# A change to a kernel

A Trainium2 kernel in Tile for eight cores. Each change is traced through the code before it is run; then its result is given, and at the end why.

## The inputs

From the reference program:

~~~python
kernel_name = 'mk_xattn_ffn_d1_seqx_r2_0ffeea'
~~~

The reference program's inputs, by name, type and shape, before any split over the cores:

~~~text
x: bfloat16 [4, 1024, 512]
ctx_1024: bfloat16 [4, 1024, 512]
L0_xattn_Wq: bfloat16 [512, 512]
L0_xattn_Wk: bfloat16 [512, 512]
L0_xattn_Wv: bfloat16 [512, 512]
L0_xattn_bv: bfloat16 [512]
L0_xattn_Wo: bfloat16 [512, 512]
L0_xattn_bo: bfloat16 [512]
L0_ffn_controller: bfloat16 [512, 32, 4]
L0_ffn_f1: bfloat16 [512, 32, 4, 32]
L0_ffn_bias: bfloat16 [32, 4, 32]
L0_ffn_f2: bfloat16 [32, 4, 32, 512]
~~~

## The kernel

This version passes the check below.

~~~python
from collections import deque
import numpy as np
import ml_dtypes
import concourse.bass as bass
from concourse import mybir
from concourse.kernels.custom_comms.operand import get_peer_info
from concourse.libnrt import PhysicalAddress
from concourse.replica_groups import logical_to_physical_core_id
FP32 = mybir.dt.float32
BF16 = mybir.dt.bfloat16
ACT = mybir.ActivationFunctionType
ALU = mybir.AluOpType
AX = mybir.AxisListType
ENG = mybir.EngineType
SCALE = float(1.0 / np.sqrt(32.0))
EPS = 1e-5
DEN_MIN = 1e-15
DEN_MAX = 1e15
GROUPS = [list(range(8))]
C_BM = 0
C_REP = C_BM + 128
C_GM = C_REP + 1024
C_IND = C_GM + 256
C_ONE = C_IND + 1024
C_TIE = C_ONE + 128
C_BD = C_TIE + 256
C_E0 = C_BD
C_END = C_E0 + 128
def input_shard_spec():
    pair = ("core_a", "core_b")
    return {
        "x": (pair, None, None),
        "ctx_1024": (pair, None, None),
        "L0_xattn_Wk": ("hbm", None),
        "L0_xattn_Wv": ("hbm", None),
        "L0_xattn_bv": ("hbm",),
    }
def _const_table():
    c = np.zeros((128, C_END), np.float32)
    p = np.arange(128)[:, None]
    r = np.arange(128)[None]
    c[:, C_BM:C_REP] = (p // 32) == (r % 32) // 8
    for q in range(8):
        c[:, C_REP + 128 * q : C_REP + 128 * (q + 1)] = p == 16 * q + 4 * (r // 32) + (r % 32) // 8
    t = np.arange(256)[None]
    c[:, C_GM:C_IND] = (p % 8) == (t // 32)
    cc = np.arange(512)[None]
    for b in range(2):
        c[:, C_IND + 512 * b : C_IND + 512 * (b + 1)] = p == 16 * b + cc // 32
    c[:, C_ONE:C_TIE] = 1.0
    c[0, C_TIE:C_BD] = np.tile(np.linspace(0.0, 1e-6, 32, dtype=np.float32), 8)
    c[0, C_E0:C_END] = 1.0
    return c.astype(ml_dtypes.bfloat16)
def _mask_table():
    m = np.zeros((2, 128, 2, 2, 64), np.float32)
    c = np.arange(64)
    for h in range(2):
        s = 64 * (c // 32) + 32 * h + c % 32
        m[h] = (np.arange(128)[:, None] < s[None])[:, None, None]
        m[h, 0, 1, 0, 0] = 1.0
    return m.reshape(256, 256).astype(ml_dtypes.bfloat16)
def _causal_table():
    p = np.arange(128)
    t = np.arange(1024)
    m = np.zeros((2, 128, 4, 1024), np.float32)
    for h in range(2):
        for T in range(4):
            row = 256 * T + 64 * (p // 32) + 32 * h + p % 32
            m[h, :, T] = np.where(t[None] < row[:, None], 0.0, -1e30)
    m[0, 0, 0, 0] = 0.0
    return m.reshape(256, 4096).astype(ml_dtypes.bfloat16)
def kernel(tc, ins, outs):
    nc = tc.nc
    x, ctx, out = ins["x"], ins["ctx_1024"], outs[0]
    h = nc.sync.partition_id() % 2
    consts = nc.inline_tensor(_const_table(), name="own_consts")
    eye = nc.inline_tensor(np.eye(128).astype(ml_dtypes.bfloat16), name="own_eye")
    bounce = nc.dram_tensor("own_bounce", [128, 8, 512], BF16)
    causal = nc.inline_tensor(_causal_table(), name="own_causal")
    masks = nc.inline_tensor(_mask_table(), name="own_masks")
    with (
        tc.sbuf_pool(name="w", bufs=1) as wp,
        tc.sbuf_pool(name="work", bufs=2) as kp,
        tc.psum_pool(name="ps", bufs=1) as pp,
    ):
        clock = {"t": 0.0, "mm": 0}
        def mm_tile(dt=FP32):
            clock["mm"] += 1
            return pp.tile([128, 512], dt, name="mm", tag="mm", bufs=3)
        ident = wp.tile([128, 128], BF16, name="ident")
        cst = wp.tile([128, C_END], BF16, name="cst")
        msk = wp.tile([128, 2, 2, 64], BF16, name="msk")
        x_sb = wp.tile([128, 4, 512], BF16, name="x_sb")
        every = [wp.tile([128, 8, 512], BF16, name="every%d" % u) for u in range(2)]
        wkT = wp.tile([128, 4, 256], BF16, name="wkT")
        wvT = wp.tile([128, 4, 256], BF16, name="wvT")
        wqT = wp.tile([128, 4, 512], BF16, name="wqT")
        woT = wp.tile([128, 4, 512], BF16, name="woT")
        ctxT = wp.tile([128, 4, 1024], BF16, name="ctxT", tag="C")
        xv = x[0].rearrange("(T j two r) d -> j two r T d", T=4, j=4, two=2, r=32)
        wq = ins["L0_xattn_Wq"]
        wo = ins["L0_xattn_Wo"]
        bv = wp.tile([128, 256], BF16, name="bv")
        bo = wp.tile([128, 512], BF16, name="bo")
        ctl = wp.tile([128, 4, 128], BF16, name="ctl")
        bia = wp.tile([128, 128], BF16, name="bia")
        hs = nc.scalar.partition_id() % 2
        for j in range(3):
            nc.scalar.dma_start(out=x_sb[32 * j : 32 * j + 32], in_=xv[j, bass.ds(hs, 1)].rearrange("o r T d -> (o r) T d"))
        nc.sync.dma_start_transpose(out=ctxT[:, :, 0:512], in_=ctx[0, 0:512, :])
        nc.sync.dma_start_transpose(out=wkT[:], in_=ins["L0_xattn_Wk"][:, :])
        nc.sync.dma_start_transpose(out=wqT[:, :, 0:256], in_=wq[bass.ds(h * 256, 256), :])
        nc.sync.dma_start_transpose(out=wvT[:], in_=ins["L0_xattn_Wv"][:, :])
        nc.sync.dma_start_transpose(out=ctxT[:, :, 512:1024], in_=ctx[0, 512:1024, :])
        nc.sync.dma_start_transpose(out=wqT[:, :, 256:512], in_=wq[bass.ds((1 - h) * 256, 256), :])
        nc.sync.dma_start_transpose(out=woT[:, 0:2], in_=wo[:, bass.ds(h * 256, 256)])
        nc.sync.dma_start_transpose(out=woT[:, 2:4], in_=wo[:, bass.ds((1 - h) * 256, 256)])
        nc.scalar.preload_act_table_set("natural_log_exp_and_others")
        f1 = wp.tile([128, 4, 4096], BF16, name="f1")
        f2 = wp.tile([128, 32, 512], BF16, name="f2")
        f1v = ins["L0_ffn_f1"].rearrange("(k p) e s f -> p k (e s f)", p=128)
        f2v = ins["L0_ffn_f2"].rearrange("e s f d -> (s f) e d")
        eps_t = wp.tile([128, 1], FP32, name="eps_t")
        nc.vector.memset(eps_t[:], EPS)
        xn = wp.tile([128, 4, 512], BF16, name="xn", tag="D")
        xnT = wp.tile([128, 4, 512], BF16, name="xnT", tag="E")
        QT = wp.tile([128, 4, 512], BF16, name="QT")
        KTs = [wp.tile([128, 2, 2, 512], BF16, name="KT%d" % i) for i in range(2)]
        Vs = [wp.tile([128, 8, 8, 33], BF16, name="V%d" % i) for i in range(2)]
        attnT = wp.tile([128, 4, 512], BF16, name="attnT")
        x1 = wp.tile([128, 4, 512], FP32, name="x1")
        xb = wp.tile([128, 2, 512], FP32, name="xb")
        recs = wp.tile([128, 2, 4, 2, 4], FP32, name="recs")
        x2 = wp.tile([128, 4, 512], BF16, name="x2", tag="D")
        x2T = wp.tile([128, 4, 512], BF16, name="x2T", tag="E")
        yout = wp.tile([128, 4, 512], BF16, name="yout")
        state = {"evac": 0}
        def evac(out_ap, in_ap, eng=None):
            if eng is None:
                state["evac"] += 1
                eng = "v" if state["evac"] % 2 else "s"
            if eng == "v":
                nc.vector.tensor_copy(out=out_ap, in_=in_ap)
            else:
                nc.scalar.copy(out=out_ap, in_=in_ap)
        def transpose8(dst, c0, srcs, eng=None):
            n = len(srcs)
            clock["mm"] += 1
            ps = pp.tile([128, 1024], BF16, name="mm", tag="mm", bufs=3)
            for i, src in enumerate(srcs):
                for k in range(4):
                    nc.tensor.transpose(ps[:, 512 * i + 128 * k : 512 * i + 128 * k + 128], src[:, 128 * k : 128 * k + 128], ident[:])
            evac(
                dst[:, :, c0 : c0 + 128 * n].rearrange("p k (i c) -> p i k c", i=n),
                ps[:, 0 : 512 * n].rearrange("p (i k c) -> p i k c", i=n, k=4), eng,
            )
        def ln_stats(src, Ts):
            n = len(Ts)
            mv = kp.tile([128, n, 2], FP32, name="mv%d" % n)
            for i, T in enumerate(Ts):
                st = kp.tile([128, 6], FP32, name="st", bufs=4)
                nc.vector.bn_stats(out=st[:], in_=src[:, T])
                nc.vector.bn_aggr(out=mv[:, i], in_=st[:])
            rs = kp.tile([128, n], FP32, name="rs%d" % n)
            nc.scalar.activation(out=rs[:], in_=mv[:, :, 1], func=ACT.Ln, bias=eps_t[:])
            nc.scalar.activation(out=rs[:], in_=rs[:], func=ACT.Exp, scale=-0.5)
            return mv, rs
        def ln_apply(dst, src, Ts, mv, rs):
            for i, T in enumerate(Ts):
                nc.vector.tensor_scalar(
                    out=dst[:, T], in0=src[:, T], scalar1=mv[:, i, 0:1], scalar2=rs[:, i : i + 1],
                    op0=ALU.subtract, op1=ALU.mult,
                )
        def blocks(src2d):
            return [src2d[:, 128 * k : 128 * k + 128] for k in range(4)]
        def q_proj(m, half, eng="v"):
            ps = mm_tile()
            c = slice(256 * half, 256 * half + 256)
            for k in range(4):
                nc.tensor.matmul(ps[:, 0:256], lhsT=wqT[:, k, 128 * m : 128 * m + 128], rhs=xnT[:, k, c], start=k == 0, stop=k == 3)
            evac(QT[:, m, c], ps[:, 0:256], eng)
            yield 0.55, 0.0, False
        def k_proj(m, c, eng=None):
            ps = mm_tile()
            for k in range(4):
                nc.tensor.matmul(
                    ps[:], lhsT=wkT[:, k, 128 * m : 128 * m + 128], rhs=ctxT[:, k, 512 * c : 512 * c + 512],
                    start=k == 0, stop=k == 3,
                )
                if k == 1:
                    yield 0.55, 0.0, True
            evac(KTs[0][:, c, m], ps[:], eng)
            yield 0.55, 0.0, False
        def v_proj(t2):
            ps = mm_tile()
            for u in range(2):
                t = 2 * t2 + u
                for k in range(4):
                    nc.tensor.matmul(
                        ps[:, 256 * u : 256 * u + 256], lhsT=ctxT[:, k, 128 * t : 128 * t + 128], rhs=wvT[:, k],
                        start=k == 0 and u == 0, stop=k == 3, skip_group_check=True,
                    )
                if u == 0:
                    yield 0.6, 0.0, True
            nc.vector.tensor_tensor(
                out=Vs[0][:, 2 * t2 : 2 * t2 + 2, :, 0:32],
                in0=ps[:].rearrange("p (u a c) -> p u a c", u=2, a=8),
                in1=bv[:].rearrange("p (a c) -> p a c", a=8).unsqueeze(1).broadcast_to([128, 2, 8, 32]), op=ALU.add,
            )
            yield 0.6, 0.0, False
        def unit_qk(m, half, tp):
            base = 256 * half
            off = max(0, 128 * tp - base)
            KT = KTs[m // 2]
            s = [pp.tile([128, 2, 2, 256], FP32, name="s", tag="s", bufs=2) for _ in range(2)]
            for u in range(2):
                for hd in range(4):
                    r = 32 * hd
                    t = 2 * tp + u
                    nc.tensor.matmul(
                        s[hd // 2][:, hd % 2, u, off:256],
                        lhsT=KT[r : r + 32, t // 4, m % 2, 128 * (t % 4) : 128 * (t % 4) + 128],
                        rhs=QT[r : r + 32, m, base + off : base + 256],
                        start=True, stop=True, tile_position=(r, 0),
                    )
            return s
        def unit_exp(m, half, tp, hp, s, pt):
            off = max(0, 128 * tp - 256 * half)
            hs = slice(2 * hp, 2 * hp + 2)
            nc.scalar.activation(out=pt[:, hs, :, off:256], in_=s[:, :, :, off:256], func=ACT.Exp, scale=SCALE)
        def unit_mask(m, half, tp, pt):
            off = 128 * tp - 256 * half
            if off < 0:
                return
            nc.gpsimd.memset(pt[:, :, 1, off : off + 64], 0.0)
            for u in range(2):
                c = off + 64 * u
                nc.gpsimd.tensor_tensor(
                    out=pt[:, :, u, c : c + 64], in0=pt[:, :, u, c : c + 64],
                    in1=msk[:, 1 if tp == 0 else 0, u].unsqueeze(1).broadcast_to([128, 4, 64]), op=ALU.mult,
                )
        def unit_pv(m, half, tp, pt, pv):
            off = max(0, 128 * tp - 256 * half)
            V = Vs[m // 2]
            nt = 2 * half + 2
            for u in range(2):
                t = 2 * tp + u
                for sb in range(off // 128, 2):
                    for a in range(4):
                        nc.tensor.matmul(
                            pv[:, sb, a], lhsT=pt[:, a, u, 128 * sb : 128 * sb + 128], rhs=V[:, t, 4 * (m % 2) + a, :],
                            start=(t == 0 and sb == 0 and a == 0), stop=(u == 1 and tp == min(nt - 1, 2 * half + sb)), skip_group_check=True,
                        )
        def unit_norm(m, half, pv):
            rec = recs[:, half, m]
            nc.vector.reciprocal(out=rec, in_=pv[:, :, :, 32])
            at = kp.tile([128, 2, 128], BF16, name="at")
            nc.vector.tensor_tensor(
                out=at[:].rearrange("p b (a c) -> p b a c", a=4), in0=pv[:, :, :, 0:32],
                in1=rec.unsqueeze(3).broadcast_to([128, 2, 4, 32]), op=ALU.mult,
            )
            return at
        def unit_out(m, half, at):
            ps = mm_tile(BF16)
            for sb in range(2):
                nc.tensor.transpose(ps[:, 128 * sb : 128 * sb + 128], at[:, sb], ident[:])
            evac(attnT[:, m, 256 * half : 256 * half + 256], ps[:, 0:256], "v")
        class Stream:
            def __init__(self, gen):
                self.gen, self.ready, self.hold, self.done = gen, 0.0, None, False
            def step(self):
                before = clock["mm"]
                r = next(self.gen, None)
                if r is None:
                    self.done = True
                    self.hold = None
                    return
                clock["t"] = max(clock["t"], self.ready) + r[0]
                self.ready = clock["t"] + r[1]
                if not r[2]:
                    self.hold = None
                elif self.hold is None:
                    self.hold = before
        def settle(streams, n, but=None):
            for st in streams:
                while st is not but and st.hold is not None and clock["mm"] + n - st.hold > 3:
                    st.step()
        def run_filler(streams, until, heat=False):
            while clock["t"] < until:
                for st in streams:
                    if not st.done and st.ready <= clock["t"] + 0.05:
                        settle(streams, 2, st)
                        st.step()
                        break
                else:
                    if heat:
                        settle(streams, 1)
                        ps = mm_tile()
                        while clock["t"] < until:
                            nc.tensor.matmul(ps[:], lhsT=warm[:, 0:128], rhs=warm[:], start=True, stop=True)
                            clock["t"] += 0.27
                    return
        def attention(units, dues, streams, after):
            pend = deque()
            pv = {}
            late = deque()
            act = 0.0
            def flush():
                m, half, tp, pt = pend.popleft()
                if tp == 0:
                    pv[m, half] = pp.tile([128, 2, 4, 33], FP32, name="pv", tag="pv", bufs=1)
                unit_pv(m, half, tp, pt, pv[m, half])
                clock["t"] += 0.3
                if tp == 2 * half + 1:
                    late.append((m, half, unit_norm(m, half, pv.pop((m, half)))))
                    after(m, half)
            for i, (m, half, tp) in enumerate(units):
                while dues and dues[0][0] <= i:
                    st = dues.popleft()[1]
                    while not st.done:
                        settle(streams, 1, st)
                        st.step()
                pt = kp.tile([128, 4, 2, 256], BF16, name="pt", bufs=3)
                s = unit_qk(m, half, tp)
                for hp in range(2):
                    unit_exp(m, half, tp, hp, s[hp], pt)
                unit_mask(m, half, tp, pt)
                full = 128 * tp - 256 * half <= 0
                clock["t"] = max(clock["t"], act) + 0.4
                act = clock["t"] + (2.05 if full else 1.2)
                if late:
                    settle(streams, 1)
                    unit_out(*late.popleft())
                    clock["t"] += 0.2
                if len(pend) > 1:
                    flush()
                pend.append((m, half, tp, pt))
                print(i, clock, act, len(dues))
                run_filler([st for _, st in dues] + streams, act - 0.3, True)
            while pend or late:
                out = late.popleft() if late else None
                if pend:
                    flush()
                if out:
                    settle(streams, 1)
                    unit_out(*out)
                run_filler(streams, clock["t"] + 0.5)
        flags = wp.tile([128, 8, 16], BF16, name="flags")
        def share_range_check():
            ends = kp.tile([128, 4], FP32, name="ends", bufs=1)
            flat = recs[:].rearrange("p h m b a -> p (h m b a)")
            nc.vector.tensor_reduce(out=ends[:, 0:1], in_=flat, axis=AX.X, op=ALU.min)
            nc.vector.tensor_reduce(out=ends[:, 1:2], in_=flat, axis=AX.X, op=ALU.max)
            nc.vector.tensor_scalar(out=ends[:, 2:3], in0=ends[:, 0:1], scalar1=1.0 / DEN_MAX, scalar2=None, op0=ALU.is_ge)
            nc.vector.tensor_scalar(out=ends[:, 3:4], in0=ends[:, 1:2], scalar1=1.0 / DEN_MIN, scalar2=None, op0=ALU.is_le)
            good = wp.tile([128, 16], BF16, name="good")
            nc.vector.tensor_tensor(
                out=good[:], in0=ends[:, 2:3].broadcast_to([128, 16]), in1=ends[:, 3:4].broadcast_to([128, 16]), op=ALU.mult,
            )
            with tc.collective(replica_groups=GROUPS, shared_outs=[flags[:]], sems=1) as cc:
                cc.remote_dma_broadcast_einops(flags[:], good[:], remote_sem=cc.sems[0], repeat="R p f -> S p R f")
                cc.wait_inc(cc.sems[0], 16, acquire=[flags[:]])
        def rows_in_range():
            worst = kp.tile([128, 1], BF16, name="worst", bufs=1)
            nc.vector.tensor_reduce(out=worst[:], in_=flags[:].rearrange("p r f -> p (r f)"), axis=AX.X, op=ALU.min)
            ps = mm_tile()
            nc.tensor.matmul(ps[:, 0:1], lhsT=cst[:, C_ONE : C_ONE + 128], rhs=worst[:], start=True, stop=True)
            count = kp.tile([128, 1], mybir.dt.int32, name="count", bufs=1)
            nc.vector.tensor_copy(out=count[:], in_=ps[:, 0:1])
            return count
        def attention_with_max():
            with tc.For_i(0, 4, 1) as T:
                rows = bass.ds(T * 128, 128)
                hide = kp.tile([128, 1024], BF16, name="hide", tag="inner", bufs=1)
                nc.sync.dma_start(out=hide[:], in_=causal[bass.ds(h * 128, 128), bass.ds(T * 1024, 1024)])
                qs = kp.tile([128, 4, 128], BF16, name="qs", tag="perm")
                nc.vector.tensor_copy(out=qs[:], in_=QT[:, :, rows])
                for m in range(4):
                    at = kp.tile([128, 128], BF16, name="at")
                    for a in range(4):
                        rr = 32 * a
                        ps = pp.tile([128, 1024], FP32, name="s", tag="s", bufs=2)
                        for c in range(2):
                            nc.tensor.matmul(
                                ps[:, 512 * c : 512 * c + 512], lhsT=qs[rr : rr + 32, m],
                                rhs=KTs[m // 2][rr : rr + 32, c, m % 2],
                                start=True, stop=True, tile_position=(rr, 0),
                            )
                        sc = kp.tile([128, 1024], FP32, name="sc", tag="pt", bufs=3)
                        nc.vector.tensor_tensor(out=sc[:], in0=ps[:], in1=hide[:], op=ALU.add)
                        col = kp.tile([128, 4], FP32, name="col")
                        nc.vector.tensor_reduce(out=col[:, 0:1], in_=sc[:], axis=AX.X, op=ALU.max)
                        nc.vector.tensor_scalar(out=col[:, 1:2], in0=col[:, 0:1], scalar1=-SCALE, scalar2=None, op0=ALU.mult)
                        pr = kp.tile([128, 1024], BF16, name="pr", tag="pt", bufs=3)
                        nc.scalar.activation(out=pr[:], in_=sc[:], func=ACT.Exp, scale=SCALE, bias=col[:, 1:2])
                        nc.vector.tensor_reduce(out=col[:, 2:3], in_=pr[:], axis=AX.X, op=ALU.add)
                        nc.vector.reciprocal(out=col[:, 3:4], in_=col[:, 2:3])
                        pst = pp.tile([128, 1024], BF16, name="mm", tag="mm", bufs=3)
                        for k in range(8):
                            nc.tensor.transpose(pst[:, 128 * k : 128 * k + 128], pr[:, 128 * k : 128 * k + 128], ident[:])
                        prT = kp.tile([128, 1024], BF16, name="prT", tag="pt", bufs=3)
                        nc.vector.tensor_copy(out=prT[:], in_=pst[:])
                        po = pp.tile([128, 32], FP32, name="pv", tag="pv", bufs=1)
                        for k in range(8):
                            nc.tensor.matmul(
                                po[:], lhsT=prT[:, 128 * k : 128 * k + 128], rhs=Vs[m // 2][:, k, 4 * (m % 2) + a, 0:32],
                                start=k == 0, stop=k == 7,
                            )
                        nc.vector.tensor_scalar(out=at[:, rr : rr + 32], in0=po[:], scalar1=col[:, 3:4], scalar2=None, op0=ALU.mult)
                    ps = mm_tile(BF16)
                    nc.tensor.transpose(ps[:, 0:128], at[:], ident[:])
                    nc.vector.tensor_copy(out=attnT[:, m, rows], in_=ps[:, 0:128])
        def ffn_steps(half):
            T0, c0 = 2 * half, 256 * half
            Ts = (T0, T0 + 1)
            engs = ("s", "v") if half else ("v", "v")
            for T in Ts:
                ps = mm_tile()
                if half:
                    nc.tensor.matmul(ps[:], lhsT=ident[:], rhs=x_sb[:, T], start=True, stop=False)
                    nc.tensor.matmul(ps[:], lhsT=cst[:, C_E0:C_END], rhs=bo[:], start=False, stop=False)
                for k in range(4):
                    nc.tensor.matmul(ps[:], lhsT=attnT[:, k, 128 * T : 128 * T + 128], rhs=woT[:, k], start=k == 0 and not half, stop=k == 3)
                    if k == 1:
                        yield 0.6, 0.0, True
                st = kp.tile([128, 6], FP32, name="st", bufs=4)
                if half:
                    nc.vector.bn_stats(out=st[:], in_=ps[:])
                    nc.scalar.copy(out=x1[:, T], in_=ps[:])
                else:
                    nc.vector.tensor_tensor(out=x1[:, T], in0=ps[:], in1=xb[:, T], op=ALU.add)
                    nc.vector.bn_stats(out=st[:], in_=x1[:, T])
                mv = kp.tile([128, 2], FP32, name="mv1")
                nc.vector.bn_aggr(out=mv[:], in_=st[:])
                rs = kp.tile([128, 1], FP32, name="rs1")
                nc.scalar.activation(out=rs[:], in_=mv[:, 1:2], func=ACT.Ln, bias=eps_t[:])
                nc.scalar.activation(out=rs[:], in_=rs[:], func=ACT.Exp, scale=-0.5)
                nc.vector.tensor_scalar(
                    out=x2[:, T], in0=x1[:, T], scalar1=mv[:, 0:1], scalar2=rs[:], op0=ALU.subtract, op1=ALU.mult,
                )
                yield 0.6, (0.0 if T == T0 else 1.2 if half else 4.0), False
            perm = kp.tile([128, 256], BF16, name="perm")
            permT = kp.tile([128, 2, 128], BF16, name="permT", bufs=1)
            def choose(i, n):
                w = 128 * n
                lg = mm_tile()
                for k in range(4):
                    nc.tensor.matmul(
                        lg[:, 0:w], lhsT=ctl[:, k], rhs=x2T[:, k, c0 + 128 * i : c0 + 128 * i + w], start=k == 0, stop=False,
                    )
                nc.tensor.matmul(lg[:, 0:w], lhsT=cst[:, C_ONE : C_ONE + 128], rhs=cst[:, C_TIE : C_TIE + w], start=False, stop=True)
                gmax = kp.tile([128, 8], FP32, name="gmax")
                lgv = lg[:, 0:w].rearrange("p (g t) -> p g t", t=32)
                nc.vector.tensor_reduce(out=gmax[:, 0 : 4 * n], in_=lgv, axis=AX.X, op=ALU.max)
                nc.vector.tensor_tensor(
                    out=perm[:, 128 * i : 128 * i + w].rearrange("p (g t) -> p g t", t=32), in0=lgv,
                    in1=gmax[:, 0 : 4 * n].unsqueeze(2).broadcast_to([128, 4 * n, 32]), op=ALU.is_equal,
                )
            def turn(i, n):
                ps = mm_tile(BF16)
                for u in range(n):
                    nc.tensor.transpose(ps[:, 128 * u : 128 * u + 128], perm[:, 128 * (i + u) : 128 * (i + u) + 128], ident[:])
                nc.vector.tensor_copy(out=permT[:, i : i + n], in_=ps[:, 0 : 128 * n].rearrange("p (u c) -> p u c", u=n))
            if half:
                transpose8(x2T, 128 * T0, [x2[:, T0]], "s")
                yield 0.35, 0.7, False
                choose(0, 1)
                yield 0.6, 0.3, False
                transpose8(x2T, 128 * T0 + 128, [x2[:, T0 + 1]], "s")
                yield 0.35, 0.7, False
                turn(0, 1)
                choose(1, 1)
                yield 0.7, 0.2, False
            else:
                transpose8(x2T, 128 * T0, [x2[:, T] for T in Ts], "v")
                yield 0.6, 1.0, False
                choose(0, 2)
                yield 0.9, 1.8, False
                turn(0, 2)
                yield 0.2, 0.7, False
            pm = wp.tile([128, 8, 256], BF16, name="pm") if half else None
            def combine_matrix(q2):
                ps = mm_tile()
                for v in range(2):
                    q = 2 * q2 + v
                    nc.tensor.matmul(
                        ps[:, 256 * v : 256 * v + 256], lhsT=cst[:, C_REP + 128 * q : C_REP + 128 * q + 128], rhs=perm[:],
                        start=True, stop=True,
                    )
                nc.vector.tensor_tensor(
                    out=pm[:, 2 * q2 : 2 * q2 + 2], in0=ps[:].rearrange("p (v c) -> p v c", v=2),
                    in1=cst[:, C_GM : C_GM + 256].unsqueeze(1).broadcast_to([128, 2, 256]), op=ALU.mult,
                )
            disp = wp.tile([128, 8, 4, 128], BF16, name="disp", tag="C")
            for g in range(0, 8, 2):
                if half:
                    if g == 4:
                        turn(1, 1)
                        combine_matrix(0)
                        combine_matrix(1)
                    big = pp.tile([128, 2, 512], FP32, name="s", tag="s", bufs=2)
                    pss = [big[:, 0], big[:, 1]]
                else:
                    pss = [mm_tile()[:], mm_tile()[:]]
                for k in range(4):
                    for a in range(2):
                        r = 32 * ((g + a) % 4)
                        nc.tensor.matmul(
                            pss[a][:, 128 * k : 128 * k + 128], lhsT=x2[r : r + 32, T0 + g // 4, 128 * k : 128 * k + 128],
                            rhs=permT[r : r + 32, g // 4], start=True, stop=True, tile_position=(r, 0),
                        )
                if half:
                    evac(disp[:, g : g + 2].rearrange("p a k c -> p a (k c)"), big[:], "v" if g == 2 else "s")
                    if g > 2:
                        combine_matrix(g // 2)
                else:
                    for a in range(2):
                        evac(disp[:, g + a].rearrange("p k c -> p (k c)"), pss[a], "v")
                yield 0.5, (0.3 if half else 1.0), False
            inner = kp.tile([128, 32, 32], BF16, name="inner", bufs=1)
            for b in range(2):
                ps = mm_tile()
                for e in range(16):
                    for k in range(4):
                        ee = 16 * b + e
                        nc.tensor.matmul(
                            ps[:, 32 * e : 32 * e + 32], lhsT=f1[:, k, 128 * ee : 128 * ee + 128],
                            rhs=disp[:, :, k, 4 * ee : 4 * ee + 4].rearrange("p g s -> p s g"), start=(e == 0 and k == 0), stop=False, skip_group_check=True,
                        )
                    if e % 4 == 3 and (half == 0 or e == 7):
                        yield 0.35, 0.0, True
                nc.tensor.matmul(ps[:], lhsT=bia[:], rhs=cst[:, C_IND + 512 * b : C_IND + 512 * b + 512], start=False, stop=True, skip_group_check=True)
                nc.vector.scalar_tensor_tensor(
                    out=inner[:, 16 * b : 16 * b + 16].rearrange("p (a e) c -> p a (e c)", a=4),
                    in0=ps[:].rearrange("p (a c) -> p a c", a=4), scalar=0.0,
                    in1=cst[:, C_BM:C_REP].unsqueeze(1).broadcast_to([128, 4, 128]), op0=ALU.max, op1=ALU.mult,
                )
                yield 0.35, (1.3 if b else 0.0), False
            inter = wp.tile([128, 8, 512], BF16, name="inter")
            for q in range(0, 8, 2):
                if half:
                    big = pp.tile([128, 2, 512], FP32, name="s", tag="s", bufs=2)
                    pss = [big[:, 0], big[:, 1]]
                else:
                    pss = [mm_tile()[:], mm_tile()[:]]
                for v in range(2):
                    for a in range(4):
                        e = 4 * (q + v) + a
                        nc.tensor.matmul(
                            pss[v][32 * a : 32 * a + 32], lhsT=inner[:, e], rhs=f2[:, e], start=True, stop=True, tile_position=(0, 32 * a),
                        )
                if half:
                    evac(inter[:, q : q + 2], big[:], "sv"[q // 2 % 2])
                else:
                    for v in range(2):
                        evac(inter[:, q + v], pss[v], "vs"[v])
                    if q % 4:
                        nc.sync.dma_start(
                            out=bounce[:].rearrange("(q c) g d -> (c g) q d", q=8)[:, q - 2 : q + 2], in_=inter[:, q - 2 : q + 2],
                        )
                yield 0.8, 0.5, False
            if not half:
                sets = wp.tile([128, 8, 512], BF16, name="sets")
                for i in range(2):
                    nc.sync.dma_start(out=sets[64 * i : 64 * i + 64], in_=bounce[64 * i : 64 * i + 64])
                yield 0.0, 5.0, False
            for u in range(2):
                ps = mm_tile()
                if half:
                    for q in range(8):
                        nc.tensor.matmul(ps[:], lhsT=pm[:, q, 128 * u : 128 * u + 128], rhs=inter[:, q], start=q == 0, stop=q == 7)
                else:
                    for j in range(4):
                        nc.tensor.matmul(
                            ps[32 * j : 32 * j + 32], lhsT=perm[:, 128 * u + 32 * j : 128 * u + 32 * j + 32], rhs=sets[:, 4 * u + j],
                            start=True, stop=True, tile_position=(0, 32 * j),
                        )
                nc.vector.tensor_tensor(out=yout[:, T0 + u], in0=ps[:], in1=x1[:, T0 + u], op=ALU.add)
                yield 0.5, 0.0, False
        def route(arm, r):
            phys = logical_to_physical_core_id(arm.logical - arm.logical % 8 + r, arm.node_id_4)
            return get_peer_info(arm.pa, PhysicalAddress.from_phys(phys, node_id=arm.node_id_4))
        def pair_exchange(part):
            K = [t[:, part] for t in KTs]
            V = [t[:, 4 * part : 4 * part + 4] for t in Vs]
            with tc.collective(replica_groups=GROUPS, shared_outs=[K[1], V[1]], sems=2, alternate_barrier_sems=True) as cc:
                for arm in tc.SwitchCoreId([ENG.Pool], n=256):
                    to = route(arm, arm.logical % 8 ^ 1)
                    kw = dict(pid=to.peer_pid, routing_id=to.peer_routing_id, dma_engine_mask=to.peer_dma_mask)
                    cc.remote_dma(K[1], K[0], remote_sem=cc.sems[0], **kw)
                    cc.remote_dma(V[1], V[0], remote_sem=cc.sems[1], **kw)
                for k in (2 * part, 2 * part + 1):
                    nc.gpsimd.memset(f1[0:1, k, 0:1], 0.0)
                    nc.sync.dma_start(out=f1[:, k], in_=f1v[:, k])
                for k in range(4 * part):
                    nc.gpsimd.memset(f2[0:1, 8 * k, 0:1], 0.0)
                    nc.sync.dma_start(out=f2[:, 8 * k : 8 * k + 8], in_=f2v[:, 8 * k : 8 * k + 8])
                cc.wait_inc(cc.sems[0], 16, acquire=[K[1]])
                cc.wait_inc(cc.sems[1], 16, acquire=[V[1]])
        ov = out.rearrange("b (T j two r) d -> T j r b two d", T=4, j=4, two=2, r=32)
        def gather(half, clear=False):
            with tc.collective(replica_groups=GROUPS, shared_outs=[e[:] for e in every], sems=2, alternate_barrier_sems=True) as cc:
                for u in range(2):
                    src = yout[:, 2 * half + u]
                    for arm in tc.SwitchCoreId([ENG.Pool], n=256):
                        me = arm.logical % 8
                        if me:
                            to = route(arm, 0)
                            cc.remote_dma(
                                every[u][:, me], src, remote_sem=cc.sems[u],
                                pid=to.peer_pid, routing_id=to.peer_routing_id, dma_engine_mask=to.peer_dma_mask,
                            )
                            if clear:
                                nc.gpsimd.memset(every[u][:], 0.0)
                            continue
                        cc.wait_entry_barrier(synchronizes=[every[u][:]])
                        total = 0
                        for r in range(1, 8):
                            phys = logical_to_physical_core_id(arm.logical + r, arm.node_id_4)
                            frm = PhysicalAddress.from_phys(phys, node_id=arm.node_id_4)
                            total += bin(get_peer_info(frm, arm.pa).peer_dma_mask).count("1")
                        nc.gpsimd.tensor_copy(out=every[u][:, 0], in_=src)
                        cc.wait_inc(cc.sems[u], total, acquire=[every[u][:]])
                    for j in range(4):
                        for w in range(2):
                            (nc.scalar if half and w else nc.sync).dma_start(
                                out=ov[2 * half + u, j, :, :, w],
                                in_=every[u][32 * j : 32 * j + 32].rearrange("p (b two) d -> p b two d", two=2)[:, :, w],
                            )
        with tc.manual_schedule(engines={ENG.PE, ENG.Pool}):
            hp = nc.gpsimd.partition_id() % 2
            nc.gpsimd.dma_start(out=x_sb[96:128], in_=xv[3, bass.ds(hp, 1)].rearrange("o r T d -> (o r) T d"))
            nc.gpsimd.dma_start(out=ident[:], in_=eye[:, :])
            nc.gpsimd.dma_start(out=bo[:], in_=ins["L0_xattn_bo"][:].unsqueeze(0).broadcast_to([128, 512]))
            nc.gpsimd.dma_start(out=bv[:], in_=ins["L0_xattn_bv"][:].unsqueeze(0).broadcast_to([128, 256]))
            nc.gpsimd.dma_start(out=msk[:], in_=masks[bass.ds(hp * 128, 128)].rearrange("p (i a c) -> p i a c", i=2, a=2))
            nc.gpsimd.memset(bia[:], 0.0)
            nc.gpsimd.memset(Vs[0][:, :, :, 32:33], 1.0)
            warm = wp.tile([128, 512], BF16, name="warm")
            nc.vector.memset(warm[:], 0.0)
            ps = mm_tile()
            for _ in range(9):
                nc.tensor.matmul(ps[:], lhsT=warm[:, 0:128], rhs=warm[:], start=True, stop=True)
            def xn_t(T, eng=None):
                transpose8(xnT, 128 * T, [xn[:, T], xn[:, T + 1]], eng)
            def ln(T):
                mv, rs = ln_stats(x_sb, (T, T + 1))
                ln_apply(xn, x_sb, (T, T + 1), mv, rs)
            ln(0)
            for T in range(2):
                nc.gpsimd.tensor_tensor(out=xb[:, T], in0=x_sb[:, T], in1=bo[:], op=ALU.add)
            nc.gpsimd.dma_start(out=cst[:], in_=consts[:, :])
            nc.gpsimd.dma_start(out=ctl[:], in_=ins["L0_ffn_controller"].rearrange("(k p) e s -> p k (e s)", p=128))
            nc.gpsimd.dma_start(out=bia[0:32], in_=ins["L0_ffn_bias"].rearrange("e s f -> e (s f)"))
            def now(gen):
                for _ in gen:
                    pass
            def piece(cost, f, *a):
                f(*a)
                yield cost, 0.0, False
            now(k_proj(0, 0, "s"))
            now(k_proj(1, 0, "s"))
            xn_t(0, "v")
            now(v_proj(0))
            now(q_proj(0, 0, "s"))
            now(v_proj(1))
            dues = deque()
            for due, gen in (
                (1, piece(0.0, pair_exchange, 0)),
                (2, q_proj(1, 0, "v")),
                (4, q_proj(2, 0, "v")),
                (5, piece(0.0, ln, 2)),
                (6, q_proj(3, 0, "v")),
                (8, piece(0.6, xn_t, 2, "v")),
                (8, q_proj(0, 1, "v")),
                (10, k_proj(0, 1, "v")),
                (11, k_proj(1, 1, "v")),
                (12, v_proj(2)),
                (12, v_proj(3)),
                (12, piece(0.0, pair_exchange, 1)),
                (12, q_proj(1, 1, "v")),
                (16, q_proj(2, 1, "v")),
                (20, q_proj(3, 1, "v")),
            ):
                dues.append((due, Stream(gen)))
            units = [(m, 0, tp) for m in range(4) for tp in range(2)] + [(m, 1, tp) for m in range(4) for tp in range(4)]
            small = Stream(ffn_steps(0))
            small.ready = 1e9
            def after(m, half):
                if (m, half) == (3, 0):
                    print("SMALL", clock)
                    small.ready = clock["t"] + 2.0
            attention(units, dues, [small], after)
            big = Stream(ffn_steps(1))
            print("ATT", clock)
            sent, count = False, None
            n = 0
            while not big.done:
                if small.done or big.ready <= clock["t"] + 0.05 and small.ready > clock["t"] + 0.05:
                    settle([small], 2)
                    big.step()
                    n += 1
                elif small.ready <= clock["t"] + 0.05:
                    settle([big], 2)
                    small.step()
                else:
                    clock["t"] = min(big.ready, small.ready)
                if n >= 6 and small.done and not sent:
                    sent = True
                    share_range_check()
                    gather(0, clear=True)
                if n >= 16 and sent and count is None:
                    count = rows_in_range()
            print("END", clock, n, small.done, sent)
            assert sent and count is not None
            gather(1)
            safe = nc.values_load(count[0:1, 0:1], min_val=0, max_val=128)
            with tc.If(safe < 128, preferred_fallthrough_block=False):
                attention_with_max()
                for half in range(2):
                    for _ in ffn_steps(half):
                        pass
                    gather(half)
~~~

## The check

Each version is built for the chip and then run in the instruction-level simulator with its race detector on. The run must end, and the outputs must be finite and agree with the reference within bounds. A version can fail by a data race, a semaphore race, a deadlock, NaN or inf, wrong values, a read of memory that it has not written, or a refusal by the build. The simulator fills memory that was never written with NaN and refuses most reads of bytes that still belong to an earlier tile. Tile gives a tile its slot at its first write; tiles of one tag take their slots in the order in which the code first writes them, while other ready work may be reordered; a deadlock over slots is found when the kernel is built.

## Change 1, to the kernel above

~~~diff
--- before.py
+++ after.py
@@ -23,9 +23,8 @@
 C_IND = C_GM + 256
 C_ONE = C_IND + 1024
 C_TIE = C_ONE + 128
-C_BD = C_TIE + 256
-C_E0 = C_BD
-C_END = C_E0 + 128
+C_BD = C_TIE + 128
+C_END = C_BD
 def input_shard_spec():
     pair = ("core_a", "core_b")
     return {
@@ -48,8 +47,7 @@
     for b in range(2):
         c[:, C_IND + 512 * b : C_IND + 512 * (b + 1)] = p == 16 * b + cc // 32
     c[:, C_ONE:C_TIE] = 1.0
-    c[0, C_TIE:C_BD] = np.tile(np.linspace(0.0, 1e-6, 32, dtype=np.float32), 8)
-    c[0, C_E0:C_END] = 1.0
+    c[0, C_TIE:C_BD] = np.tile(np.linspace(0.0, 1e-6, 32, dtype=np.float32), 4)
     return c.astype(ml_dtypes.bfloat16)
 def _mask_table():
     m = np.zeros((2, 128, 2, 2, 64), np.float32)
@@ -91,7 +89,7 @@
         cst = wp.tile([128, C_END], BF16, name="cst")
         msk = wp.tile([128, 2, 2, 64], BF16, name="msk")
         x_sb = wp.tile([128, 4, 512], BF16, name="x_sb")
-        every = [wp.tile([128, 8, 512], BF16, name="every%d" % u) for u in range(2)]
+        every = [wp.tile([128, 8, 512], BF16, name="every%d" % u) for u in range(3)]
         wkT = wp.tile([128, 4, 256], BF16, name="wkT")
         wvT = wp.tile([128, 4, 256], BF16, name="wvT")
         wqT = wp.tile([128, 4, 512], BF16, name="wqT")
@@ -285,6 +283,12 @@
             for st in streams:
                 while st is not but and st.hold is not None and clock["mm"] + n - st.hold > 3:
                     st.step()
+        def heater(until, streams):
+            settle(streams, 1)
+            ps = mm_tile()
+            while clock["t"] < until:
+                nc.tensor.matmul(ps[:], lhsT=wkT[:, 0, 0:128], rhs=wkT[:, 0:2], start=True, stop=True)
+                clock["t"] += 0.27
         def run_filler(streams, until, heat=False):
             while clock["t"] < until:
                 for st in streams:
@@ -294,11 +298,7 @@
                         break
                 else:
                     if heat:
-                        settle(streams, 1)
-                        ps = mm_tile()
-                        while clock["t"] < until:
-                            nc.tensor.matmul(ps[:], lhsT=warm[:, 0:128], rhs=warm[:], start=True, stop=True)
-                            clock["t"] += 0.27
+                        heater(until, streams)
                     return
         def attention(units, dues, streams, after):
             pend = deque()
@@ -418,7 +418,7 @@
                 ps = mm_tile()
                 if half:
                     nc.tensor.matmul(ps[:], lhsT=ident[:], rhs=x_sb[:, T], start=True, stop=False)
-                    nc.tensor.matmul(ps[:], lhsT=cst[:, C_E0:C_END], rhs=bo[:], start=False, stop=False)
+                    nc.tensor.matmul(ps[:], lhsT=cst[0:1, C_ONE : C_ONE + 128], rhs=bo[0:1], start=False, stop=False)
                 for k in range(4):
                     nc.tensor.matmul(ps[:], lhsT=attnT[:, k, 128 * T : 128 * T + 128], rhs=woT[:, k], start=k == 0 and not half, stop=k == 3)
                     if k == 1:
@@ -438,7 +438,7 @@
                 nc.vector.tensor_scalar(
                     out=x2[:, T], in0=x1[:, T], scalar1=mv[:, 0:1], scalar2=rs[:], op0=ALU.subtract, op1=ALU.mult,
                 )
-                yield 0.6, (0.0 if T == T0 else 1.2 if half else 4.0), False
+                yield 0.6, (0.0 if T == T0 else 1.2 if half else 3.4), False
             perm = kp.tile([128, 256], BF16, name="perm")
             permT = kp.tile([128, 2, 128], BF16, name="permT", bufs=1)
             def choose(i, n):
@@ -448,7 +448,7 @@
                     nc.tensor.matmul(
                         lg[:, 0:w], lhsT=ctl[:, k], rhs=x2T[:, k, c0 + 128 * i : c0 + 128 * i + w], start=k == 0, stop=False,
                     )
-                nc.tensor.matmul(lg[:, 0:w], lhsT=cst[:, C_ONE : C_ONE + 128], rhs=cst[:, C_TIE : C_TIE + w], start=False, stop=True)
+                nc.tensor.matmul(lg[:, 0:w], lhsT=cst[:, C_ONE : C_ONE + 128], rhs=cst[:, C_TIE : C_TIE + 128].unsqueeze(1).broadcast_to([128, n, 128]), start=False, stop=True)
                 gmax = kp.tile([128, 8], FP32, name="gmax")
                 lgv = lg[:, 0:w].rearrange("p (g t) -> p g t", t=32)
                 nc.vector.tensor_reduce(out=gmax[:, 0 : 4 * n], in_=lgv, axis=AX.X, op=ALU.max)
@@ -473,11 +473,11 @@
                 yield 0.7, 0.2, False
             else:
                 transpose8(x2T, 128 * T0, [x2[:, T] for T in Ts], "v")
-                yield 0.6, 1.0, False
+                yield 0.6, 0.8, False
                 choose(0, 2)
-                yield 0.9, 1.8, False
+                yield 0.7, 1.0, False
                 turn(0, 2)
-                yield 0.2, 0.7, False
+                yield 0.2, 0.5, False
             pm = wp.tile([128, 8, 256], BF16, name="pm") if half else None
             def combine_matrix(q2):
                 ps = mm_tile()
@@ -516,7 +516,7 @@
                 else:
                     for a in range(2):
                         evac(disp[:, g + a].rearrange("p k c -> p (k c)"), pss[a], "v")
-                yield 0.5, (0.3 if half else 1.0), False
+                yield 0.5, (0.3 if half else 0.6), False
             inner = kp.tile([128, 32, 32], BF16, name="inner", bufs=1)
             for b in range(2):
                 ps = mm_tile()
@@ -537,6 +537,13 @@
                 )
                 yield 0.35, (1.3 if b else 0.0), False
             inter = wp.tile([128, 8, 512], BF16, name="inter")
+            sums = []
+            def combine(qs):
+                for u in range(2):
+                    if len(sums) < 2:
+                        sums.append(mm_tile())
+                    for q in qs:
+                        nc.tensor.matmul(sums[u][:], lhsT=pm[:, q, 128 * u : 128 * u + 128], rhs=inter[:, q], start=q == 0, stop=q == 7)
             for q in range(0, 8, 2):
                 if half:
                     big = pp.tile([128, 2, 512], FP32, name="s", tag="s", bufs=2)
@@ -558,18 +565,22 @@
                         nc.sync.dma_start(
                             out=bounce[:].rearrange("(q c) g d -> (c g) q d", q=8)[:, q - 2 : q + 2], in_=inter[:, q - 2 : q + 2],
                         )
-                yield 0.8, 0.5, False
+                if half and q > 2:
+                    combine((q - 4, q - 3))
+                yield 0.8, (0.0 if half else 0.4), half == 1
             if not half:
-                sets = wp.tile([128, 8, 512], BF16, name="sets")
+                sets = wp.tile([128, 8, 512], BF16, name="sets", tag="S")
                 for i in range(2):
                     nc.sync.dma_start(out=sets[64 * i : 64 * i + 64], in_=bounce[64 * i : 64 * i + 64])
                 yield 0.0, 5.0, False
             for u in range(2):
-                ps = mm_tile()
                 if half:
-                    for q in range(8):
-                        nc.tensor.matmul(ps[:], lhsT=pm[:, q, 128 * u : 128 * u + 128], rhs=inter[:, q], start=q == 0, stop=q == 7)
+                    if u == 0:
+                        combine((4, 5))
+                        combine((6, 7))
+                    ps = sums[u]
                 else:
+                    ps = mm_tile()
                     for j in range(4):
                         nc.tensor.matmul(
                             ps[32 * j : 32 * j + 32], lhsT=perm[:, 128 * u + 32 * j : 128 * u + 32 * j + 32], rhs=sets[:, 4 * u + j],
@@ -598,34 +609,39 @@
                 cc.wait_inc(cc.sems[0], 16, acquire=[K[1]])
                 cc.wait_inc(cc.sems[1], 16, acquire=[V[1]])
         ov = out.rearrange("b (T j two r) d -> T j r b two d", T=4, j=4, two=2, r=32)
-        def gather(half, clear=False):
-            with tc.collective(replica_groups=GROUPS, shared_outs=[e[:] for e in every], sems=2, alternate_barrier_sems=True) as cc:
+        def gather(half):
+            if not half:
+                every[3:] = [wp.tile([128, 8, 512], BF16, name="every3", tag="S")]
+            slots = every[2 * half : 2 * half + 2]
+            with tc.collective(replica_groups=GROUPS, shared_outs=[e[:] for e in slots], sems=2, alternate_barrier_sems=True) as cc:
                 for u in range(2):
                     src = yout[:, 2 * half + u]
+                    all8 = slots[u]
                     for arm in tc.SwitchCoreId([ENG.Pool], n=256):
                         me = arm.logical % 8
                         if me:
                             to = route(arm, 0)
                             cc.remote_dma(
-                                every[u][:, me], src, remote_sem=cc.sems[u],
+                                all8[:, me], src, remote_sem=cc.sems[u],
                                 pid=to.peer_pid, routing_id=to.peer_routing_id, dma_engine_mask=to.peer_dma_mask,
                             )
-                            if clear:
-                                nc.gpsimd.memset(every[u][:], 0.0)
+                            if not half:
+                                nc.gpsimd.memset(all8[:], 0.0)
+                                nc.gpsimd.memset(every[2 + u][:], 0.0)
                             continue
-                        cc.wait_entry_barrier(synchronizes=[every[u][:]])
+                        cc.wait_entry_barrier(synchronizes=[all8[:]])
                         total = 0
                         for r in range(1, 8):
                             phys = logical_to_physical_core_id(arm.logical + r, arm.node_id_4)
                             frm = PhysicalAddress.from_phys(phys, node_id=arm.node_id_4)
                             total += bin(get_peer_info(frm, arm.pa).peer_dma_mask).count("1")
-                        nc.gpsimd.tensor_copy(out=every[u][:, 0], in_=src)
-                        cc.wait_inc(cc.sems[u], total, acquire=[every[u][:]])
+                        nc.gpsimd.tensor_copy(out=all8[:, 0], in_=src)
+                        cc.wait_inc(cc.sems[u], total, acquire=[all8[:]])
                     for j in range(4):
                         for w in range(2):
                             (nc.scalar if half and w else nc.sync).dma_start(
                                 out=ov[2 * half + u, j, :, :, w],
-                                in_=every[u][32 * j : 32 * j + 32].rearrange("p (b two) d -> p b two d", two=2)[:, :, w],
+                                in_=all8[32 * j : 32 * j + 32].rearrange("p (b two) d -> p b two d", two=2)[:, :, w],
                             )
         with tc.manual_schedule(engines={ENG.PE, ENG.Pool}):
             hp = nc.gpsimd.partition_id() % 2
@@ -636,11 +652,11 @@
             nc.gpsimd.dma_start(out=msk[:], in_=masks[bass.ds(hp * 128, 128)].rearrange("p (i a c) -> p i a c", i=2, a=2))
             nc.gpsimd.memset(bia[:], 0.0)
             nc.gpsimd.memset(Vs[0][:, :, :, 32:33], 1.0)
-            warm = wp.tile([128, 512], BF16, name="warm")
-            nc.vector.memset(warm[:], 0.0)
+            warm = yout[:, 0]
+            nc.vector.memset(warm, 0.0)
             ps = mm_tile()
             for _ in range(9):
-                nc.tensor.matmul(ps[:], lhsT=warm[:, 0:128], rhs=warm[:], start=True, stop=True)
+                nc.tensor.matmul(ps[:], lhsT=warm[:, 0:128], rhs=warm, start=True, stop=True)
             def xn_t(T, eng=None):
                 transpose8(xnT, 128 * T, [xn[:, T], xn[:, T + 1]], eng)
             def ln(T):
@@ -696,7 +712,9 @@
             sent, count = False, None
             n = 0
             while not big.done:
-                if small.done or big.ready <= clock["t"] + 0.05 and small.ready > clock["t"] + 0.05:
+                if small.done and big.ready > clock["t"] + 0.2:
+                    heater(big.ready, [big])
+                elif small.done or big.ready <= clock["t"] + 0.05 and small.ready > clock["t"] + 0.05:
                     settle([small], 2)
                     big.step()
                     n += 1
@@ -704,11 +722,11 @@
                     settle([big], 2)
                     small.step()
                 else:
-                    clock["t"] = min(big.ready, small.ready)
+                    heater(min(big.ready, small.ready), [small, big])
                 if n >= 6 and small.done and not sent:
                     sent = True
                     share_range_check()
-                    gather(0, clear=True)
+                    gather(0)
                 if n >= 16 and sent and count is None:
                     count = rows_in_range()
             print("END", clock, n, small.done, sent)
~~~

### Trace

1. The diff in order.
- Constants: `C_TIE` shrinks to 128 columns, `C_E0` goes, `C_END = C_BD`.
- `every` gets three tiles.
- `heater` is new and reads `wkT`; `run_filler` calls it.
- The `bo` matmul becomes K=1.
- Some yield times change, and the tie row is broadcast.
- `sums`/`combine` split the final half-1 sum, holding two `mm` banks.
- `sets` takes tag "S".
- `gather` uses slots 0,1 for half 0 and 2,3 for half 1, `every3` being on tag "S"; it clears all four.
- `warm` becomes `yout[:, 0]`.
- The last loop calls `heater`.

2. Table. The tile of 32 values times 4 gives 128, matching `C_TIE:C_BD`. No printed line reads `C_E0` any more. In `choose(0, 2)` the moving operand is [128,2,128] against an output of 256 columns; `disp[...].rearrange("p g s -> p s g")` is already a 3-D operand over a 2-D output. Columns 128..255 repeat the same 32-periodic values, so the ties are unchanged.

3. Is the K=1 bias sum the same? Formerly row 0 of `C_E0` was one and the others zero; now `cst[0:1, C_ONE...]` is one on partition 0 and `bo[0:1]` is its row. Both start at partition 0 and add `bo` to all 128 output rows. Could it collide in PSUM as a different row tile? It uses row group 0, which the full-height neighbours use too, so it does not sit on disjoint rows beside them. The same bank receives the writes in issue order.

4. SBUF space, bytes per partition.
- wp small and weights: ident 256, cst 2688·2 = 5376, msk 512, x_sb 4096, every 24576, wkT+wvT 4096, wqT+woT 8192, C 8192, bv/bo/ctl/bia 2816: 58112.
- f1 and f2 65536, eps 32: 123680.
- D, E 8192; QT 4096; KTs 8192; Vs 8448; attnT 4096; x1 8192; xb 4096; recs 256; yout 4096; flags and good 288: 173632.
- pm 4096, inter 8192, S 8192: 194112.
- kp: pt 3·4096 = 12288, at 1024, inner 2048, perm 2·1024 = 2048, permT 512, st 128, and mv2, rs2, mv1, rs1, col, gmax at 64 each = 384, ends/worst/count 96: 18528.

The total is 212640. The Trainium skill gives about 208 KiB usable per partition, so about 200 bytes remain. Without the 1024 saved by `warm` and 512 by the table it would not fit; with them it does on the printed tiles. Unseen small allocations could still matter.

5. `warm = yout[:, 0]`: the memset writes it before the nine matmuls read it, and the later `yout[:, T0 + u]` write is to the same tile, so the write-after-read is tracked. `heater` reads `wkT[:, 0:2]`, 2·256 = 512 columns, loaded by the transpose DMA and on no shared tag.

6. `combine`, by hand. q=0 and q=2: no call. q=4: `combine((0, 1))` opens `sums[0]` with start at q=0, then `sums[1]`. q=6: (2,3). At u=0: (4,5), (6,7), stop at 7. Every q occurs once per bank, in order. `inter[:, 0:2]` was evacuated at q=0, and `combine_matrix(0)`..`(3)` ran at g=4 and 6, so `pm` is whole. The two sums are separate 2 KiB banks, so one start cannot clear the other's bits.

7. Can the two open banks starve the three `mm` slots? The q=0 step in half 1 allocates on tag "s", so hold is M = the count there. After q=4 the count is M+2. One more tile takes the third slot. `heater` and small steps go through `settle`, which steps `big` once the count would pass 3. `rows_in_range` allocates without settle, but takes one. Half 1 yields number 4, 8, 12 (disp), 16 (inner), 20 (inter), 22. At n=16 with no uncounted step, nothing is open; with up to four uncounted settle steps it is at 20, where two sums plus one count tile make three. n still reaches 16, since 23−4 = 19.

8. After the u=0 yield hold is None though `sums[1]` is not yet read. Would another allocation follow? That yield has delay 0, so the heater condition `big.ready > clock["t"] + 0.2` is false and u=1 steps next if small is done. Were small still active, the pending read is a DVE add, outside the manual PE/Pool order. That leaves no printed cycle.

9. Does the last loop progress, and can small's hold be crossed? `heater` raises the clock in 0.27 steps past `until`, so the idle branch ends. All held yields of small have delay 0, hence small is ready and is chosen before `big`. The g=4 step with three mm tiles then never meets an open small tile. `permT` and `inner` have one slot; small's shortened delays move it earlier, away from `big`'s writes.

10. Tag "S" order: `sets` in `small`, then `every3` in `gather(0)`, which runs only after `small.done`. In the `If`, `sets` follows the last DMA reading `every3`, then a new `every3`. Main-path writes and reads close before each successor, so no slot cycle shows.

11. Core 0 skips the memset of `every3`. Could a peer's gather(1) write land while core 0 still reads `sets`? Its Pool arm does `nc.gpsimd.tensor_copy(out=all8[:, 0], in_=src)` for u=1, which needs yout[:,1], made after the last matmul over `sets`. gather(1) lists `every3` in `shared_outs` and follows. How the builder places the ready signal is not printed.

12. Are all bytes of slots 2,3 written before the output DMA? Core 0: column 0 by tensor_copy, 1..7 by remote DMA, acquired by `wait_inc`. Others: `nc.gpsimd.memset(every[2 + u][:], 0.0)` in gather(0), u=0 and 1, indices 2 and 3. gather(0) has its own tiles, so gather(1) cannot overwrite data still being stored.

13. Weighing: no hunk reaches a failure. The riskiest new access is the remote write into `every3` over the old `sets` bytes, closed by core 0's `tensor_copy` of yout ahead of gather(1); next is the margin of about 200 bytes. The forecast is that the version passes.

Verdict before the run: it passes the check (chance of passing: 80 in 100).

### Result

The version passed the check.

## Why change 1 passed

A near version read memory that it had not written, or went out of bounds:

~~~text
concourse.bass_interp.WorkerFailure: Worker process crashed during simulation: 4 (exit code 1), 5 (exit code 1), 6 (exit code 1), 7 (exit code 1), 8 (exit code 1)
Worker 4 raised RuntimeError: Attempt to read data for sbuf tensor every3_4206 (id: 111) accessed memory that's potentially conflicting with
- sets_2504 (line 572, id: 95)
(The other workers' errors are in this exception's `raised`, and on stderr.)
~~~

From that version to this one:

~~~diff
--- before.py
+++ after.py
@@ -610,6 +610,8 @@
                 cc.wait_inc(cc.sems[1], 16, acquire=[V[1]])
         ov = out.rearrange("b (T j two r) d -> T j r b two d", T=4, j=4, two=2, r=32)
-        def gather(half, clear=False):
-            slots = every[0:2] if not half else [every[2], wp.tile([128, 8, 512], BF16, name="every3", tag="S")]
+        def gather(half):
+            if not half:
+                every[3:] = [wp.tile([128, 8, 512], BF16, name="every3", tag="S")]
+            slots = every[2 * half : 2 * half + 2]
             with tc.collective(replica_groups=GROUPS, shared_outs=[e[:] for e in slots], sems=2, alternate_barrier_sems=True) as cc:
                 for u in range(2):
@@ -624,8 +626,7 @@
                                 pid=to.peer_pid, routing_id=to.peer_routing_id, dma_engine_mask=to.peer_dma_mask,
                             )
-                            if clear:
+                            if not half:
                                 nc.gpsimd.memset(all8[:], 0.0)
-                                if u:
-                                    nc.gpsimd.memset(every[2][:], 0.0)
+                                nc.gpsimd.memset(every[2 + u][:], 0.0)
                             continue
                         cc.wait_entry_barrier(synchronizes=[all8[:]])
@@ -726,5 +727,5 @@
                     sent = True
                     share_range_check()
-                    gather(0, clear=True)
+                    gather(0)
                 if n >= 16 and sent and count is None:
                     count = rows_in_range()
~~~

The place most likely to break is `every3`, which takes over the tag "S" bytes from `sets`. In `gather(1)` the output DMAs stand after the arms, so all eight cores read all of `all8`. Only core 0 receives the data: its arm has `tensor_copy(out=all8[:, 0], in_=src)` and `wait_inc(..., acquire=[all8[:]])`. On the other seven, `remote_dma` writes core 0's `all8[:, me]`, not their own tile. They need a local write first, and `nc.gpsimd.memset(every[2 + u][:], 0.0)` in `gather(0)` supplies it: u=0 clears `every[2]`, u=1 clears `every[3]`. That requires `every3` to exist by then, which `every[3:] = [...]` under `if not half` ensures.

The near version created `every3` only inside the slots of `gather(1)` and, of the two tiles that `gather(1)` reads, cleared just `every[2]`. A core other than 0 then stored `every3` without ever writing it. The message names exactly this pair: a read of `every3_4206` over bytes of `sets_2504`. How workers are numbered against cores is not printed.

The rule, that most reads of bytes of an earlier tile through a tile not yet written are refused, comes from the stated check and the message.

The trace in hindsight. Step 12 decided it: it named the memset of indices 2 and 3 on the seven other cores. Step 9 is false in "The g=4 step with three mm tiles": `turn(1, 1)`, `combine_matrix(0)`, `combine_matrix(1)` and, as g > 2, `combine_matrix(2)` make four, each read within the step, so the conclusion stands. Step 4's sum recounts to 212640, leaving about 200 bytes. The pass settles that the build accepts the space and that no slot cycle arises. Step 7's "up to four uncounted settle steps" is a guess: the printed holds alone allow up to eight (steps 2, 4, 14, 16 and 18 to 21 start while a hold is open), which would leave n at 15; that `count` was set is shown by the assert holding. Step 11 rests on left-out barrier placement; the simulator reported no race there, which settles nothing for the chip.

To carry over. When a gather's receive tile moves onto a tag whose slot held another tile, check each core that runs the final read, not only the root: a core that only sends needs its own write of the whole new tile first.
